# Attention key-tile order (diagonal tiles first) and a double-buffered, unrolled output projection

A Trainium2 kernel in raw Bass, reviewed for correctness before it was run.

## The reference

~~~python
import numpy as np
import jax
import jax.numpy as jnp
def _softmax(x, axis=-1):
    return jax.nn.softmax(x, axis=axis)
def _gelu(x):
    return jax.nn.gelu(x, approximate=True)
def _silu(x):
    return jax.nn.silu(x)
def _sigmoid(x):
    return jax.nn.sigmoid(x)
def _layernorm(x, axis=-1, eps=1e-05):
    m = jnp.mean(x, axis=axis, keepdims=True)
    v = jnp.var(x, axis=axis, keepdims=True)
    return (x - m) / jnp.sqrt(v + eps)
def _scatter_add(tgt, idx, src, axis=0):
    return tgt.at[idx].add(src)
def _segment_sum(src, seg, n):
    return jax.ops.segment_sum(src, seg, n)
kernel_name = 'mk_macaron_d2_jaxref_r8_b5838c'
def setup_inputs(seed: int=0):
    np.random.seed(seed)
    _w = jnp.asarray
    def _L0_attn_setup():
        import jax, jax.numpy as jnp
        import numpy as np
        import math
        N_EMBD = 256
        N_HEADS = 16
        HEAD_DIM = N_EMBD // N_HEADS
        CTX = 256
        def alibi_bias(seq_len: int, n_heads: int) -> jnp.ndarray:
            i = jnp.arange(seq_len)[:, None]
            j = jnp.arange(seq_len)[None, :]
            pos = jnp.where(j <= i, (j - i).astype(jnp.float32), 0.0)
            slopes = 2.0 ** (-8.0 / jnp.arange(1, n_heads + 1, dtype=jnp.float32))
            return slopes[:, None, None] * pos[None, :, :]
        def causal_mask(seq_len: int) -> jnp.ndarray:
            i = jnp.arange(seq_len)[:, None]
            j = jnp.arange(seq_len)[None, :]
            return jnp.where(j > i, -jnp.inf, 0.0).astype(jnp.float32)
        key = jax.random.key(seed)
        k_x, k_qkv, k_o = jax.random.split(key, 3)
        scale = 1.0 / math.sqrt(N_EMBD)
        x = jax.random.normal(k_x, (2, CTX, N_EMBD), dtype=jnp.float32)
        W_qkv = jax.random.normal(k_qkv, (N_EMBD, 3 * N_EMBD), dtype=jnp.float32) * scale
        W_o = jax.random.normal(k_o, (N_EMBD, N_EMBD), dtype=jnp.float32) * scale
        return {'x': x, 'W_qkv': W_qkv, 'W_o': W_o}
    _L0_attn_in = _L0_attn_setup()
    def _L0_ffn_setup():
        import jax, jax.numpy as jnp
        import numpy as np
        GROUP_SIZE = 64
        def ternary_quant(w_fp32, g=GROUP_SIZE):
            w = w_fp32.astype(jnp.bfloat16)
            w_g = w.reshape(-1, g)
            scale = jnp.clip(jnp.mean(jnp.abs(w_g), axis=-1, keepdims=True), 1e-08, None)
            q = jnp.clip(jnp.round(w_g / scale), -1, 1)
            w_hat = (q * scale).reshape(w.shape)
            return w + jax.lax.stop_gradient(w_hat - w)
        def rms_norm(x):
            eps = jnp.finfo(x.dtype).eps.astype(jnp.float32)
            xf = x.astype(jnp.float32)
            inv = jax.lax.rsqrt(jnp.mean(xf * xf, axis=-1, keepdims=True) + eps)
            return (xf * inv).astype(x.dtype)
        key = jax.random.key(seed)
        k1, k2, k3 = jax.random.split(key, 3)
        B, S, D = (2, 256, 256)
        H = 4 * D
        x = jax.random.normal(k1, (B, S, D), dtype=jnp.float32).astype(jnp.bfloat16)
        w_gate_up = jax.random.normal(k2, (2 * H, D), dtype=jnp.float32) * 0.02
        w_proj = jax.random.normal(k3, (D, H), dtype=jnp.float32) * 0.02
        return {'x': x, 'w_gate_up': w_gate_up, 'w_proj': w_proj}
    _L0_ffn_in = _L0_ffn_setup()
    def _L1_attn_setup():
        import jax, jax.numpy as jnp
        import numpy as np
        B, S, E = (2, 256, 256)
        H = 16
        D = E // H
        def _rope(x):
            s, d = (x.shape[1], x.shape[3])
            pos = jnp.arange(s, dtype=jnp.float32)[:, None]
            theta = jnp.repeat(-jnp.arange(0, d, 2, dtype=jnp.float32) / d, 2)
            theta = jnp.power(10000.0, theta)
            angles = pos * theta[None, :]
            cos = jnp.cos(angles)[None, :, None, :]
            sin = jnp.sin(angles)[None, :, None, :]
            x_shift = jnp.stack((-x[..., 1::2], x[..., ::2]), axis=-1).reshape(x.shape)
            return x * cos + x_shift * sin
        key = jax.random.key(seed)
        ks = jax.random.split(key, 9)
        sc = 1.0 / np.sqrt(E)
        return {'x': jax.random.normal(ks[0], (B, S, E), jnp.float32), 'Wq': jax.random.normal(ks[1], (E, E), jnp.float32) * sc, 'bq': jax.random.normal(ks[2], (E,), jnp.float32) * 0.01, 'Wk': jax.random.normal(ks[3], (E, E), jnp.float32) * sc, 'bk': jax.random.normal(ks[4], (E,), jnp.float32) * 0.01, 'Wv': jax.random.normal(ks[5], (E, E), jnp.float32) * sc, 'bv': jax.random.normal(ks[6], (E,), jnp.float32) * 0.01, 'Wo': jax.random.normal(ks[7], (E, E), jnp.float32) * sc, 'bo': jax.random.normal(ks[8], (E,), jnp.float32) * 0.01}
    _L1_attn_in = _L1_attn_setup()
    def _L1_ffn_setup():
        import jax, jax.numpy as jnp
        import numpy as np
        def _sparsify_2to4(h):
            B, S, I = h.shape
            g = h.reshape(B, S, I // 4, 4)
            a = jnp.abs(g)
            _, idx = jax.lax.top_k(a, 2)
            pos = jnp.arange(4)
            mask = (pos == idx[..., 0:1]) | (pos == idx[..., 1:2])
            return (g * mask.astype(g.dtype)).reshape(B, S, I)
        key = jax.random.key(seed)
        k1, k2, k3, k4 = jax.random.split(key, 4)
        B, S, H, I = (4, 256, 256, 1024)
        x = jax.random.normal(k1, (B, S, H), dtype=jnp.float32)
        w_gate = jax.random.normal(k2, (H, I), dtype=jnp.float32) / np.sqrt(H)
        w_up = jax.random.normal(k3, (H, I), dtype=jnp.float32) / np.sqrt(H)
        w_down = jax.random.normal(k4, (I, H), dtype=jnp.float32) / np.sqrt(I)
        return {'x': x, 'w_gate': w_gate, 'w_up': w_up, 'w_down': w_down}
    _L1_ffn_in = _L1_ffn_setup()
    _d = {'L0_attn_x': _L0_attn_in['x'], 'L0_attn_W_qkv': _L0_attn_in['W_qkv'], 'L0_attn_W_o': _L0_attn_in['W_o'], 'L0_ffn_w_gate_up': _L0_ffn_in['w_gate_up'], 'L0_ffn_w_proj': _L0_ffn_in['w_proj'], 'L1_attn_Wq': _L1_attn_in['Wq'], 'L1_attn_bq': _L1_attn_in['bq'], 'L1_attn_Wk': _L1_attn_in['Wk'], 'L1_attn_bk': _L1_attn_in['bk'], 'L1_attn_Wv': _L1_attn_in['Wv'], 'L1_attn_bv': _L1_attn_in['bv'], 'L1_attn_Wo': _L1_attn_in['Wo'], 'L1_attn_bo': _L1_attn_in['bo'], 'L1_ffn_w_gate': _L1_ffn_in['w_gate'], 'L1_ffn_w_up': _L1_ffn_in['w_up'], 'L1_ffn_w_down': _L1_ffn_in['w_down']}
    _x0 = _d['L0_attn_x']
    _d['L0_attn_x'] = jax.random.normal(jax.random.fold_in(jax.random.key(seed), 1), (1, 2048, 256), dtype=_x0.dtype)
    del _x0
    return _d
def reference(L0_attn_x, L0_attn_W_qkv, L0_attn_W_o, L0_ffn_w_gate_up, L0_ffn_w_proj, L1_attn_Wq, L1_attn_bq, L1_attn_Wk, L1_attn_bk, L1_attn_Wv, L1_attn_bv, L1_attn_Wo, L1_attn_bo, L1_ffn_w_gate, L1_ffn_w_up, L1_ffn_w_down):
    def _L0_attn_ref(x, W_qkv, W_o):
        import jax, jax.numpy as jnp
        import numpy as np
        import math
        N_EMBD = 256
        N_HEADS = 16
        HEAD_DIM = N_EMBD // N_HEADS
        CTX = 256
        def alibi_bias(seq_len: int, n_heads: int) -> jnp.ndarray:
            i = jnp.arange(seq_len)[:, None]
            j = jnp.arange(seq_len)[None, :]
            pos = jnp.where(j <= i, (j - i).astype(jnp.float32), 0.0)
            slopes = 2.0 ** (-8.0 / jnp.arange(1, n_heads + 1, dtype=jnp.float32))
            return slopes[:, None, None] * pos[None, :, :]
        def causal_mask(seq_len: int) -> jnp.ndarray:
            i = jnp.arange(seq_len)[:, None]
            j = jnp.arange(seq_len)[None, :]
            return jnp.where(j > i, -jnp.inf, 0.0).astype(jnp.float32)
        bsz, seq_len, n_embd = x.shape
        qkv = jnp.einsum('bsd,de->bse', x, W_qkv)
        q, k, v = jnp.split(qkv, 3, axis=-1)
        def to_heads(t):
            return t.reshape(bsz, seq_len, N_HEADS, HEAD_DIM).transpose(0, 2, 1, 3)
        q, k, v = (to_heads(q), to_heads(k), to_heads(v))
        attn = jnp.einsum('bhqd,bhkd->bhqk', q, k) / math.sqrt(HEAD_DIM)
        attn = attn + alibi_bias(seq_len, N_HEADS)[None] + causal_mask(seq_len)[None, None]
        attn = jax.nn.softmax(attn, axis=-1)
        y = jnp.einsum('bhqk,bhkd->bhqd', attn, v)
        y = y.transpose(0, 2, 1, 3).reshape(bsz, seq_len, n_embd)
        return jnp.einsum('bsd,de->bse', y, W_o)
    def _L0_ffn_ref(x, w_gate_up, w_proj):
        import jax, jax.numpy as jnp
        import numpy as np
        GROUP_SIZE = 64
        def ternary_quant(w_fp32, g=GROUP_SIZE):
            w = w_fp32.astype(jnp.bfloat16)
            w_g = w.reshape(-1, g)
            scale = jnp.clip(jnp.mean(jnp.abs(w_g), axis=-1, keepdims=True), 1e-08, None)
            q = jnp.clip(jnp.round(w_g / scale), -1, 1)
            w_hat = (q * scale).reshape(w.shape)
            return w + jax.lax.stop_gradient(w_hat - w)
        def rms_norm(x):
            eps = jnp.finfo(x.dtype).eps.astype(jnp.float32)
            xf = x.astype(jnp.float32)
            inv = jax.lax.rsqrt(jnp.mean(xf * xf, axis=-1, keepdims=True) + eps)
            return (xf * inv).astype(x.dtype)
        wq_gu = ternary_quant(w_gate_up)
        gu = jnp.einsum('bsd,hd->bsh', x, wq_gu)
        gate, up = jnp.split(gu, 2, axis=-1)
        h = jax.nn.silu(gate) * up
        hn = rms_norm(h)
        wq_p = ternary_quant(w_proj)
        return jnp.einsum('bsh,dh->bsd', hn, wq_p)
    def _L1_attn_ref(x, Wq, bq, Wk, bk, Wv, bv, Wo, bo):
        import jax, jax.numpy as jnp
        import numpy as np
        B, S, E = (2, 256, 256)
        H = 16
        D = E // H
        def _rope(x):
            s, d = (x.shape[1], x.shape[3])
            pos = jnp.arange(s, dtype=jnp.float32)[:, None]
            theta = jnp.repeat(-jnp.arange(0, d, 2, dtype=jnp.float32) / d, 2)
            theta = jnp.power(10000.0, theta)
            angles = pos * theta[None, :]
            cos = jnp.cos(angles)[None, :, None, :]
            sin = jnp.sin(angles)[None, :, None, :]
            x_shift = jnp.stack((-x[..., 1::2], x[..., ::2]), axis=-1).reshape(x.shape)
            return x * cos + x_shift * sin
        b, s, e = x.shape
        xq = (jnp.einsum('bse,fe->bsf', x, Wq) + bq).reshape(b, s, H, D)
        xk = (jnp.einsum('bse,fe->bsf', x, Wk) + bk).reshape(b, s, H, D)
        xv = (jnp.einsum('bse,fe->bsf', x, Wv) + bv).reshape(b, s, H, D)
        xq = _rope(xq)
        xk = _rope(xk)
        scores = jnp.einsum('bqhd,bkhd->bhqk', xq, xk) / jnp.sqrt(jnp.float32(D))
        causal = jnp.triu(jnp.ones((s, s), bool), k=1)
        scores = jnp.where(causal[None, None], -jnp.inf, scores)
        attn = jax.nn.softmax(scores, axis=-1)
        out = jnp.einsum('bhqk,bkhd->bqhd', attn, xv).reshape(b, s, e)
        return jnp.einsum('bse,fe->bsf', out, Wo) + bo
    def _L1_ffn_ref(x, w_gate, w_up, w_down):
        import jax, jax.numpy as jnp
        import numpy as np
        def _sparsify_2to4(h):
            B, S, I = h.shape
            g = h.reshape(B, S, I // 4, 4)
            a = jnp.abs(g)
            _, idx = jax.lax.top_k(a, 2)
            pos = jnp.arange(4)
            mask = (pos == idx[..., 0:1]) | (pos == idx[..., 1:2])
            return (g * mask.astype(g.dtype)).reshape(B, S, I)
        h = jax.nn.silu(jnp.einsum('bsh,hi->bsi', x, w_gate)) * jnp.einsum('bsh,hi->bsi', x, w_up)
        h_sparse = _sparsify_2to4(h)
        return jnp.einsum('bsi,ih->bsh', h_sparse, w_down)
    x = L0_attn_x
    x = x + 0.5 * _L0_ffn_ref(_layernorm(x, axis=-1), L0_ffn_w_gate_up, L0_ffn_w_proj)
    x = x + _L0_attn_ref(_layernorm(x, axis=-1), L0_attn_W_qkv, L0_attn_W_o)
    x = x + 0.5 * _L0_ffn_ref(_layernorm(x, axis=-1), L0_ffn_w_gate_up, L0_ffn_w_proj)
    x = x + 0.5 * _L1_ffn_ref(_layernorm(x, axis=-1), L1_ffn_w_gate, L1_ffn_w_up, L1_ffn_w_down)
    x = x + _L1_attn_ref(_layernorm(x, axis=-1), L1_attn_Wq, L1_attn_bq, L1_attn_Wk, L1_attn_bk, L1_attn_Wv, L1_attn_bv, L1_attn_Wo, L1_attn_bo)
    x = x + 0.5 * _L1_ffn_ref(_layernorm(x, axis=-1), L1_ffn_w_gate, L1_ffn_w_up, L1_ffn_w_down)
    return x
_drawn_inputs = setup_inputs
def setup_inputs(seed=0):
    import zlib
    import numpy as np
    out = dict(_drawn_inputs(seed))
    spreads = {}
    factors = {'L1_attn_bq': 59.876, 'L1_attn_bk': 64.0, 'L1_attn_bv': 5.875, 'L1_attn_bo': 6.016}
    for name, (base, spread) in spreads.items():
        noise = np.random.default_rng([zlib.crc32(name.encode()), seed]).standard_normal(out[name].shape)
        drawn = base * np.exp(spread * noise) if base else spread * noise
        out[name] = jnp.asarray(drawn.astype(out[name].dtype))
    for name, factor in factors.items():
        out[name] = (out[name] * factor).astype(out[name].dtype)
    return out
~~~

## The kernel before

This version passed the check below.

Parts that the change does not touch are left out, as marked.

~~~python
from collections import namedtuple
from contextlib import ExitStack
import numpy as np
import concourse.bass as bass
from concourse import mybir
F32 = mybir.dt.float32
F32R = mybir.dt.float32r
BF16 = mybir.dt.bfloat16
ALU = mybir.AluOpType
ACT = mybir.ActivationFunctionType
AX = mybir.AxisListType
P = 128
TOK = 2048
D = 256
NT = TOK // P
BLK = 512
NB = TOK // BLK
TPB = BLK // P
KD = D // P
HEADS = 16
HD = D // HEADS
HID = 4 * D
NCH = HID // P
GCH = 4
GROUP = 64
HG = 4
NG = HEADS // HG
VW = 32
SROWS = 6 * HD
Q_PARTS = (0, 0, 1, 0, 2, 1)
K_PARTS = (0, 1, 0, 2, 0, 1)
LN_EPS = 1e-5
RMS_EPS = float(np.finfo(np.float32).eps)
NEG = -3.0e38
def ds(a, n):
    return bass.ds(a, n)
def named(g, nc, prefix, names):
    sems = [nc.alloc_semaphore(name=f"{prefix}_{n}") for n in names.split()]
# ... lines 39 to 56 left out
LN_SEMS = "stat aggr var rstd xn tr xhi xlo"
def dve_stats(e, g, s, b):
# ... lines 59 to 66 left out
    e.wait_ge(s.aggr, b + 1)
    e.tensor_scalar(g.var[:, :], g.mv[:, :, 1], LN_EPS, None, ALU.add).then_inc(s.var, 1)
def dve_normalise(e, g, s, b):
    e.wait_ge(s.rstd, b + 1)
    if not is_first(b):
        e.wait_ge(s.tr, b)
    for j in range(TPB):
        ins = e.tensor_scalar(g.xn[:, j, :], g.x[:, ds(b * TPB + j, 1), :].rearrange("p a d -> p (a d)"),
# ... lines 75 to 82 left out
def pe_transpose(e, g, s, b, src, bank=0):
    for k in range(KD):
        for j in range(TPB):
            ins = e.transpose(g.ps[:, bank + k, j * P:(j + 1) * P], src(j, k), g.ident[:, :])
    ins.then_inc(s.tr, 1)
def act_hi(e, g, s, b, bank=0):
    e.wait_ge(s.tr, b + 1)
    for k in range(KD):
        e.activation(g.xh[:, k, :], g.ps[:, bank + k, :], ACT.Copy).then_inc(s.xhi, 1)
def dve_lo(e, g, s, b, bank=0):
    for k in range(KD):
        e.wait_ge(s.xhi, b * KD + k + 1)
        e.tensor_tensor(g.xl[:, k, :], g.ps[:, bank + k, :], g.xh[:, k, :].bitcast(F32), ALU.subtract).then_inc(s.xlo, 1)
def setup_phase(nc, g, a):
    NW = KD * 2 * HID + NCH * D
    C = 512
    with ExitStack() as ctx:
        s = named(g, nc, "set", "cst xin w0 w1 w2 wb ab sums sc big neg mag wh df done misc")
        raw = ctx.enter_context(nc.sbuf_tensor("set_raw", [P, NW], F32))
        wb = ctx.enter_context(nc.sbuf_tensor("set_wb", [P, NW], BF16))
        ab = ctx.enter_context(nc.sbuf_tensor("set_abs", [P, NW], BF16))
        ones = ctx.enter_context(nc.sbuf_tensor("set_ones", [P, P], BF16))
        sc = ctx.enter_context(nc.sbuf_tensor("set_scale", [P, NW], BF16))
        SL = 4
        mag = ctx.enter_context(nc.sbuf_tensor("set_mag", [P, SL, C], BF16))
        what = ctx.enter_context(nc.sbuf_tensor("set_what", [P, SL, C], BF16))
# ... lines 109 to 120 left out
        def _(e):
# ... lines 122 to 125 left out
            for c in range(n):
                cs = slice(c * C, (c + 1) * C)
                e.wait_ge(s.wh, c + 1)
                e.tensor_tensor(what[:, c % SL, :], what[:, c % SL, :], wb[:, cs], ALU.subtract).then_inc(s.df, 1)
                e.wait_ge(s.df, c + 1)
                e.tensor_tensor(g.wt[:, cs], wb[:, cs], what[:, c % SL, :], ALU.add).then_inc(s.done, 1)
            e.wait_ge(s.done, n)
        @block.scalar
        def _(e):
            for c in range(n):
                part = 2 * HID // C
                if c % part == 0:
                    e.wait_ge([s.w0, s.w1, s.w2][c // part], 16)
                e.activation(wb[:, c * C:(c + 1) * C], raw[:, c * C:(c + 1) * C], ACT.Copy).then_inc(s.wb, 1)
                e.wait_ge(s.wb, c + 1)
                e.activation(ab[:, c * C:(c + 1) * C], wb[:, c * C:(c + 1) * C], ACT.Abs).then_inc(s.ab, 1)
        @block.tensor
        def _(e):
            e.wait_ge(s.cst, 17)
            for c in range(n):
# ... lines 146 to 148 left out
                e.matmul(g.ps[:, c % 4, :], ones[:, :], ab[:, c * C:(c + 1) * C],
                         start=True, stop=True).then_inc(s.sums, 1)
        @block.vector
        def _(e):
# ... lines 153 to 156 left out
            for c in range(n):
# ... lines 158 to 171 left out
                e.scalar_tensor_tensor(out=what[:, h, :], in0=what[:, h, :], scalar=-1.0, in1=mag[:, h, :],
                                       op0=ALU.add, op1=ALU.mult).then_inc(s.wh, 1)
def fetch(e, sem, loads):
    for dram, dims, raw in loads:
        e.dma_start(raw.rearrange("p (k n) -> p k n", k=dims[0]), dram).then_inc(sem, 16)
def split_phase(nc, g, name, splits, loads=(), small=()):
    with ExitStack() as ctx:
        s = named(g, nc, name, "w hi lo sm")
        C = 1024
# ... lines 181 to 194 left out
        def _(e):
            for i, c, m in pieces():
                if loads and i == len(splits) - len(loads) and c == 0:
                    e.wait_ge(s.w, 16 * len(loads))
                raw, hi, _ = splits[i]
                e.activation(hi[:, c:c + m], raw[:, c:c + m], ACT.Copy).then_inc(s.hi, 1)
        @block.vector
        def _(e):
            for q, (i, c, m) in enumerate(pieces()):
                raw, hi, lo = splits[i]
                e.wait_ge(s.hi, q + 1)
                e.tensor_tensor(lo[:, c:c + m], raw[:, c:c + m], hi[:, c:c + m].bitcast(F32), ALU.subtract).then_inc(s.lo, 1)
            e.wait_ge(s.lo, q + 1)
def ffn_phase(nc, g, name, ternary, out=None, ahead=()):
# ... lines 209 to 211 left out
    with ExitStack() as ctx:
        s = named(g, nc, name, names)
        def sb(n, shape, dt):
            return ctx.enter_context(nc.sbuf_tensor(f"{name}_{n}", shape, dt))
# ... lines 216 to 241 left out
        def _(e):
            def gate_up(b, c):
# ... lines 244 to 249 left out
                for half in range(2):
                    col = half * HID + c * P
                    for k in range(KD):
                        if c == 0 and half == 0:
                            e.wait_ge(s.xlo, b * KD + k + 1)
                        for q, (w, x) in enumerate(terms):
                            ins = e.matmul(g.ps[:, slots[c] + half, :], w_up[w][:, k, col:col + P], xp[x][:, k, :],
                                           start=k == 0 and q == 0, stop=k == KD - 1 and q == len(terms) - 1)
                ins.then_inc(s.gu, 1)
            def down(b, u):
                e.wait_ge(s.hlo, b * NCH + u * GCH + GCH)
                if u == 0 and not is_first(b):
                    e.wait_ge(s.res, b)
                for j in range(TPB):
                    todo = [(i, w, x) for i in range(GCH) for w, x in terms]
# ... lines 265 to 308 left out
        def _(e):
# ... lines 310 to 315 left out
            def hi(b, c):
                if not ternary:
                    e.wait_ge(s.keep, b * NCH + c + 1)
                if not is_first(b):
                    e.wait_ge(s.dn if c >= GCH else s.dnh, b)
                e.activation(hh[:, c // GCH, c % GCH, :], hs[:, c // GCH, c % GCH, :], ACT.Copy).then_inc(s.hhi, 1)
            def side(b, c):
                n = b * NCH + c
# ... lines 324 to 356 left out
        def _(e):
# ... lines 358 to 364 left out
            def lo(b, c):
                e.wait_ge(s.hhi, b * NCH + c + 1)
                e.tensor_tensor(hl[:, c // GCH, c % GCH, :], h32[:, c // GCH, c % GCH, :],
                                hh[:, c // GCH, c % GCH, :].bitcast(F32), ALU.subtract).then_inc(s.hlo, 1)
            PAIRS = [(0, 1), (0, 2), (0, 3), (1, 2), (1, 3), (2, 3)]
            def choose(b, u, i):
# ... lines 371 to 377 left out
                elif i == 2:
# ... lines 379 to 381 left out
                    e.tensor_tensor(rank[:, 2, :], win[:, 5, :], win[:, 1, :], ALU.subtract)
                    e.tensor_tensor(rank[:, 3, :], win[:, 2, :], win[:, 4, :], ALU.add).then_inc(s.sum, 1)
                else:
                    e.wait_ge(s.sum, un + 1)
                    e.tensor_tensor(rank[:, 0, :], rank[:, 0, :], win[:, 2, :], ALU.add)
                    e.tensor_tensor(rank[:, 1, :], rank[:, 1, :], win[:, 0, :], ALU.subtract)
                    e.tensor_tensor(rank[:, 2, :], rank[:, 2, :], win[:, 3, :], ALU.subtract)
                    e.tensor_tensor(rank[:, 3, :], rank[:, 3, :], win[:, 5, :], ALU.add).then_inc(s.rank, 1)
                    e.wait_ge(s.rank, un + 1)
                    for m, (bound, op) in enumerate([(1.5, ALU.is_gt), (0.5, ALU.is_gt), (-0.5, ALU.is_gt), (1.5, ALU.is_lt)]):
                        e.scalar_tensor_tensor(out=ab[:, u, m, :], in0=rank[:, m, :], scalar=bound, in1=h32[:, u, m, :],
                                               op0=op, op1=ALU.mult).then_inc(s.keep, 1)
            def mean_squares(b):
                e.wait_ge(s.sqs, b + 1)
                e.tensor_scalar(ms[:, :], g.ps[:, 4, 0:TPB], 4.0 / HID, 4.0 * RMS_EPS, ALU.mult, ALU.add).then_inc(s.ms, 1)
            def residual(b):
                if ternary:
                    e.wait_ge(s.inv, b + 1)
                e.wait_ge(s.dn, b + 1)
                for j in range(TPB):
                    xt = g.x[:, ds(b * TPB + j, 1), :].rearrange("p a d -> p (a d)")
                    ins = e.scalar_tensor_tensor(out=xt, in0=g.ps[:, 6 + j // 2, (j % 2) * D:(j % 2 + 1) * D],
                                                 scalar=inv[:, j:j + 1] if ternary else 0.5, in1=xt, op0=ALU.mult, op1=ALU.add)
                ins.then_inc(s.res, 1)
            def body(b):
                for c in range(NCH):
# ... lines 408 to 438 left out
            residual(NB - 1)
            e.wait_ge(s.res, NB)
        @block.gpsimd
        def _(e):
            def lo(b, c):
                e.wait_ge(s.hhi, b * NCH + c + 1)
                e.tensor_tensor(hl[:, c // GCH, c % GCH, :], hs[:, c // GCH, c % GCH, :],
                                hh[:, c // GCH, c % GCH, :].bitcast(F32), ALU.subtract).then_inc(s.hlo, 1)
            def sum_squares(b, u):
                for i in range(1, GCH):
                    n = b * NCH + u * GCH + i
                    e.wait_ge(s.sq, n + 1)
                    if i == 1:
                        if u == 0 and not is_first(b):
                            e.wait_ge(s.sqs, b)
                        e.tensor_tensor(ssq[:, u, :], sq[:, 0, :], sq[:, 1, :], ALU.add).then_inc(s.sqc, 2)
                    else:
                        e.wait_ge(s.sqc, n)
                        e.tensor_tensor(ssq[:, u, :], ssq[:, u, :], sq[:, i % 2, :], ALU.add).then_inc(s.sqc, 1)
            def inverse(b):
                e.wait_ge(s.ms, b + 1)
# ... lines 460 to 481 left out
        if out is not None:
            @block.sync
            def _(e):
                for b in range(NB):
                    e.wait_ge(s.res, b + 1)
                    e.dma_start(out.rearrange("(t p) d -> p t d", p=P)[:, b * TPB:(b + 1) * TPB, :],
                                g.x[:, b * TPB:(b + 1) * TPB, :]).then_inc(s.out, 16)
# ... lines 489 to 494 left out
def qkv_phase(nc, g, name, rope, a):
    names = LN_SEMS + " qk p0 r1 p1 p2 v vev vtab vinit cp0 cp1 cp2 cp3 vd kl" + (" za zc tab" if rope else "")
    with ExitStack() as ctx:
        s = named(g, nc, name, names)
        def sb(n, shape, dt):
            return ctx.enter_context(nc.sbuf_tensor(f"{name}_{n}", shape, dt))
        g.xh, g.xl = sb("xh", [P, KD, BLK], F32R), sb("xl", [P, KD, BLK], F32R)
        g.xn = sb("xn", [P, TPB, D], F32)
        NM = 4
# ... lines 504 to 514 left out
        def _(e):
# ... lines 516 to 518 left out
            def body(b):
                e.wait_ge(s.xlo, b * KD + KD)
                for m in range(NM):
                    if rope and not (is_first(b) and m < 2):
# ... lines 523 to 550 left out
        def _(e):
            def second_part(b, m):
                e.wait_ge(s.r1, b * NM + m + 1)
                e.activation(parts[:, m, 1, :], z[:, m, :], ACT.Copy).then_inc(s.p1, 1)
            def body(b):
                for m in range(NM):
# ... lines 557 to 562 left out
                    if not is_first(b):
                        e.wait_ge(cp[m], 16 * b)
                    e.activation(parts[:, m, 0, :], z[:, m, :] if rope else g.ps[:, 2 + m, :], ACT.Copy).then_inc(s.p0, 1)
                second_part(b, NM - 1)
                for v in range(2):
# ... lines 568 to 573 left out
                    e.activation(vst[:, 2 * v:2 * v + 2, :, 0:HD],
                                 g.ps[:, 6 + v, :].rearrange("p (j h d) -> p j h d", j=2, d=HD), ACT.Copy).then_inc(s.vev, 1)
                if not is_last(b):
                    act_hi(e, g, s, b + 1)
# ... lines 578 to 580 left out
        def _(e):
            def rotate(b, m):
# ... lines 583 to 587 left out
                e.scalar_tensor_tensor(out=z[:, m, :], in0=g.ps[:, slot, :], scalar=g.bqk[:, m:m + 1], in1=cs[:, 0, :],
                                       op0=ALU.add, op1=ALU.mult).then_inc(s.za, 1)
                if not (is_first(b) and m < 2):
                    e.wait_ge(s.zc, n - 1)
                e.scalar_tensor_tensor(out=zb[:, m % 2, :], in0=g.ps[:, slot + 1, :], scalar=g.bqk[:, NM + m:NM + m + 1],
                                       in1=cs[:, 1, :], op0=ALU.add, op1=ALU.mult).then_inc(s.za, 1)
            def remainder(b, m):
                e.wait_ge(s.p0, b * NM + m + 1)
                e.tensor_tensor(z[:, m, :], z[:, m, :] if rope else g.ps[:, 2 + m, :], parts[:, m, 0, :],
                                ALU.subtract).then_inc(s.r1, 1)
            def body(b):
                for m in range(NM):
# ... lines 600 to 619 left out
        def _(e):
            e.memset(vst[:, :, :, HD + 1:VW], 0.0)
            e.memset(vst[:, :, :, HD:HD + 1], 1.0).then_inc(s.vinit, 1)
            def third_part(b, m):
                e.wait_ge(s.p1, b * NM + m + 1)
                e.tensor_tensor(parts[:, m, 2, :], z[:, m, :], parts[:, m, 1, :], ALU.subtract).then_inc(s.p2, 1)
            def body(b):
                for m in range(NM):
                    if rope:
                        e.wait_ge(s.za, 2 * (b * NM + m + 1))
                        e.tensor_tensor(z[:, m, :], z[:, m, :], zb[:, m % 2, :], ALU.add).then_inc(s.zc, 1)
                    if m:
                        third_part(b, m - 1)
# ... lines 633 to 638 left out
        def _(e):
            def tables(b):
                for t in range(2):
                    e.dma_start(cs[:, t, :], a["rope"][t, :, ds(b * BLK, BLK)]).then_inc(s.tab, 16)
            def load_k(b):
                for c in range(NM // 2, NM):
                    e.wait_ge(cp[c], 16 * b + 16)
                for sec in range(6):
                    e.dma_start(g.kt[sec * HD:(sec + 1) * HD, :, ds(b * BLK, BLK)],
                                a["qk_scratch"][K_PARTS[sec], 1, :, ds(b * BLK, BLK)].rearrange("(h d) t -> d h t", d=HD)).then_inc(s.kl, 16)
            if rope:
                tables(0)
            e.dma_start(g.kt[SROWS:krows, :, :], a["kx"][0:krows - SROWS]).then_inc(s.vtab, 16)
            for b in range(NB):
                for m in range(NM):
# ... lines 654 to 670 left out
def attention_phase(nc, g, name, a, qx):
    names = "ql qrest vl0 vl1 vl2 vl3 amm mx cfin cp ct ctc cdma st ex pv ose ot ri y"
    with ExitStack() as ctx:
        s = named(g, nc, name, names)
        def sb(n, shape, dt):
            return ctx.enter_context(nc.sbuf_tensor(f"{name}_{n}", shape, dt))
# ... lines 677 to 684 left out
        crem = sb("crem", [P, HG, TPB], F32)
        crow = sb("crow", [P, TPB, 3 * HG], BF16)
        ctt = sb("ct", [3 * HG, BLK], BF16)
        osb = sb("o", [P, BLK], F32)
        rinv = sb("rinv", [P, TPB, HG], F32)
        vl = [s.vl0, s.vl1, s.vl2, s.vl3]
        psb = g.ps[:, 5, :].bitcast(BF16)
        ps_o = g.ps[:, 4, :].rearrange("p (t c) -> p t c", t=TPB)
        mask = g.cst[:, P:P + BLK]
        QLOAD = 7 * 16
        def n_units(qb, hg):
            return sum(NG * TPB * (q + 1) for q in range(qb)) + hg * (TPB * (qb + 1))
        def n_max(qb, hg):
            return sum(NG * HG * TPB * (q + 1) for q in range(qb)) + hg * (HG * TPB * (qb + 1))
        def step(qb, hg):
            return NG * qb + hg
        def very_first(qb, hg):
            return qb == 0 and isinstance(hg, int) and hg == 0
        def steps(eng, body):
            for qb in range(NB):
                later = (qb + 1,) if qb < NB - 1 else (None,)
                if qb:
                    with eng.Fori(0, NG - 2) as hg:
                        body(qb, hg, qb, hg + 1, qb, hg + 2)
                else:
                    body(0, 0, 0, 1, 0, 2)
                    body(0, 1, 0, 2, 0, 3)
                body(qb, NG - 2, qb, NG - 1, later[0], 0)
                body(qb, NG - 1, later[0], 0, later[0], 1)
        def key_tiles(qb):
            diagonal = [(TPB * qb + r, r * P) for r in range(TPB)]
            full = [(t, 0) for t in range(TPB * qb)]
            if not qb:
                return diagonal
            order = [diagonal[0]]
            for r in range(TPB - 1):
                order += [full[r], diagonal[TPB - 1 - r]]
            return order + full[TPB - 1:]
        def chunk_uses(qb, j):
            return [u for u, (kt, _) in enumerate(key_tiles(qb)) if kt // TPB == j]
        def row_unit(qb):
            return TPB * (qb + 1) - (4 if qb else 3)
        def row_place(qb):
            return 2 + 3 * (row_unit(qb) + 1)
        def early_items(qb):
            return 0 if qb is None else HG * TPB * (qb + 1) // 5
        def max_done(qb, nqb, at):
            if nqb is None:
                return 0
            n, early = HG * TPB * (nqb + 1), early_items(nqb)
            return min(n, early + -(-(n - early) * at // (row_place(qb) - (4 if qb else 2))))
        def max_early(qb, aqb, at):
            places = 3 * TPB * (qb + 1) - row_place(qb)
            return max(0, -(-early_items(aqb) * (at - row_place(qb)) // places))
        def max_items(qb):
            return [(h, t, c) for h in range(HG) for t in range(TPB) for c in range(qb + 1)]
        block = ctx.enter_context(nc.Block())
        @block.tensor
        def _(e):
            def max_product(qb, hg, k, item):
                h, t, c = item
                n = n_max(qb, hg)
                if k == 2 and not very_first(qb, hg):
                    e.wait_ge(s.ctc, step(qb, hg))
                if k == 0:
                    if qb == 0 and not very_first(qb, hg):
                        e.wait_ge(s.qrest, QLOAD)
                    else:
                        e.wait_ge(s.ql, QLOAD * (NG * (qb - 1) + hg + 2) if qb else QLOAD)
                if k >= 3:
                    e.wait_ge(s.mx, n + k - 2)
                w = BLK if c < qb else (t + 1) * P
                e.matmul(g.ps[:, 5 + (k + 1) % 3, 0:w], qt[:, ds(hg * HG + h, 1), t * P:(t + 1) * P].rearrange("p a t -> p (a t)"),
                         g.kt[0:krows, ds(hg * HG + h, 1), c * BLK:c * BLK + w].rearrange("p a t -> p (a t)"),
                         start=True, stop=True).then_inc(s.amm, 1)
            def scores(qb, hg, u, pair):
                kt, off = key_tiles(qb)[u]
                un = n_units(qb, hg) + u
                if u == 0 and pair == 0:
                    e.wait_ge(s.cdma, 16 * (step(qb, hg) + 1))
                if not (qb == 0 and isinstance(hg, int) and hg == 0 and u == 0):
                    e.wait_ge(s.ex, 2 * un - 1 + pair)
                for x in range(2):
                    h = 2 * pair + x
                    if kt >= TPB * qb:
                        e.matmul(g.ps[:, h, off:off + P], g.identb[:, :], g.later[:, :], start=True, stop=False,
                                 skip_group_check=True)
                    ins = e.matmul(g.ps[:, h, off:BLK], g.kt[0:krows, ds(hg * HG + h, 1), kt * P:(kt + 1) * P].rearrange("p a t -> p (a t)"),
                                   qt[:, ds(hg * HG + h, 1), off:BLK].rearrange("p a t -> p (a t)"),
                                   start=kt < TPB * qb, stop=True, skip_group_check=kt >= TPB * qb)
                ins.then_inc(s.st, 1)
            def values(qb, hg, u):
                kt, off = key_tiles(qb)[u]
                tiles = TPB * (qb + 1)
                un = n_units(qb, hg) + u
                e.wait_ge(s.ex, 2 * un + 2)
                j = kt // TPB
                if u == chunk_uses(qb, j)[0]:
                    e.wait_ge(vl[j], 16 * (step(qb, hg) - NG * j + 1))
                if u == 0 and not very_first(qb, hg):
                    e.wait_ge(s.y, step(qb, hg))
                for h in range(HG):
                    ins = e.matmul(g.ps[h * VW:(h + 1) * VW, 4, off:BLK], vg[:, kt, h * VW:(h + 1) * VW],
                                   pr[:, u % 2, h, off:BLK], start=u == 0, stop=qb == 0 or u == tiles - 1, skip_group_check=True)
                ins.then_inc(s.pv, 1)
            def maxima_rows(qb, hg):
                e.wait_ge(s.cfin, step(qb, hg) + 1)
                for t in range(TPB):
                    ins = e.transpose(psb[0:3 * HG, t * P:(t + 1) * P], crow[:, t, :], g.identb[:, :])
                ins.then_inc(s.ct, 1)
            def output(st):
                e.wait_ge(s.ose, st)
                for t in range(TPB):
                    ins = e.transpose(ps_o[:, t, :], osb[:, t * P:(t + 1) * P], g.ident[:, :])
                ins.then_inc(s.ot, 1)
            def body(qb, hg, nqb, nhg, aqb, ahg):
                tiles = TPB * (qb + 1)
                done = early_items(nqb)
                early = 0
                def advance(at):
                    nonlocal done, early
                    for k in range(done, max_done(qb, nqb, at)):
                        max_product(nqb, nhg, k, max_items(nqb)[k])
                        done = k + 1
                    for k in range(early, max_early(qb, aqb, at)):
                        max_product(aqb, ahg, k, max_items(aqb)[k])
                        early = k + 1
                at = 0
                for u in range(-1, tiles):
# ... lines 814 to 824 left out
                    if u == row_unit(qb) and nqb is not None:
                        maxima_rows(nqb, nhg)
            for k, item in enumerate(max_items(0)):
                max_product(0, 0, k, item)
            maxima_rows(0, 0)
# ... lines 830 to 834 left out
        def _(e):
            def maxima(qb, hg, first, end):
                n = n_max(qb, hg)
                for k, (h, t, c) in list(enumerate(max_items(qb)))[first:end]:
# ... lines 839 to 848 left out
                    else:
                        e.tensor_tensor_reduce(out=junk[:, t, 0:w], in0=src, in1=mask[:, BLK - w:BLK], scale=1.0, scalar=NEG,
                                               op0=ALU.add, op1=ALU.max, accum_out=dst).then_inc(s.mx, 1)
            def finish_maxima(qb, hg):
                e.wait_ge(s.mx, n_max(qb, hg) + HG * TPB * (qb + 1))
                st = step(qb, hg)
                e.tensor_reduce(cneg[:, :, :].rearrange("p h t -> p (h t)"), mp[:, :, 0:qb + 1], AX.X, ALU.max,
                                negate=True).then_inc(s.cp, 1)
                e.wait_ge(s.cp, 4 * st + 1)
                if not very_first(qb, hg):
# ... lines 859 to 861 left out
                e.wait_ge(s.cp, 4 * st + 2)
                e.tensor_tensor(crem[:, :, :], cneg[:, :, :], cr[:, 0], ALU.subtract).then_inc(s.cp, 1)
                e.wait_ge(s.cp, 4 * st + 3)
                e.tensor_copy(cr[:, 1], crem[:, :, :]).then_inc(s.cp, 1)
                e.wait_ge(s.cp, 4 * st + 4)
                e.tensor_tensor(cr[:, 2], crem[:, :, :], cr[:, 1], ALU.subtract).then_inc(s.cfin, 1)
            def normalise(st):
                e.wait_ge(s.ot, st)
                po = ps_o.rearrange("p t (h w) -> p t h w", h=HG)
                e.reciprocal(rinv[:, :, :], po[:, :, :, HD]).then_inc(s.ri, 1)
                e.wait_ge(s.ri, st)
                yv = g.y[:, ds((st - 1) * TPB, TPB), :].rearrange("p t (h d) -> p t h d", h=HG)
# ... lines 874 to 889 left out
            steps(e, body)
            normalise(NG * NB)
            e.wait_ge(s.y, NG * NB)
        @block.scalar
        def _(e):
            def rows(qb, hg):
                st = step(qb, hg)
                e.wait_ge(s.ct, st + 1)
                if not very_first(qb, hg):
                    e.wait_ge(s.cdma, 16 * st)
                e.activation(ctt[:, :], psb[0:3 * HG, 0:BLK], ACT.Copy).then_inc(s.ctc, 1)
            def body(qb, hg, nqb, nhg, aqb, ahg):
                for u, (kt, off) in enumerate(key_tiles(qb)):
                    un = n_units(qb, hg) + u
                    for pair in range(2):
# ... lines 905 to 907 left out
                        e.activation(pr[:, u % 2, 2 * pair:2 * pair + 2, off:BLK], g.ps[:, 2 * pair:2 * pair + 2, off:BLK],
                                     ACT.Exp, scale=HD ** -0.5).then_inc(s.ex, 1)
                    if u == row_unit(qb) + 1 and nqb is not None:
                        rows(nqb, nhg)
                e.wait_ge(s.pv, n_units(qb, hg) + TPB * (qb + 1))
                if not very_first(qb, hg):
                    e.wait_ge(s.ot, step(qb, hg))
                e.activation(osb[:, :], g.ps[:, 4, :], ACT.Copy).then_inc(s.ose, 1)
            rows(0, 0)
            steps(e, body)
        @block.sync
        def _(e):
            def load_q(qb, hg, n, loaded):
                for sec in range(6):
                    e.dma_start(qt[sec * HD:(sec + 1) * HD, ds(hg, n), :],
                                a["qk_scratch"][Q_PARTS[sec], 0, ds(hg * HD, n * HD), qb * BLK:(qb + 1) * BLK]
                                .rearrange("(h d) t -> d h t", d=HD)).then_inc(loaded, 16)
                e.dma_start(qt[SROWS:krows, ds(hg, n), :], qx[0:xrows, ds(hg, n), qb * BLK:(qb + 1) * BLK]).then_inc(loaded, 16)
            def load_v(j, hg):
                e.dma_start(vg[:, j * TPB:(j + 1) * TPB, :],
                            a["v_scratch"][:, j * TPB:(j + 1) * TPB, ds(hg * HG * VW, HG * VW)]).then_inc(vl[j], 16)
            def rows(qb, hg):
                e.wait_ge(s.ctc, step(qb, hg) + 1)
                e.dma_start(qt[SROWS:SROWS + 3, ds(hg * HG, HG), :], ctt[:, :]).then_inc(s.cdma, 16)
            def body(qb, hg, nqb, nhg):
                st = step(qb, hg)
                if nqb is not None:
                    order = [nqb] + list(range(nqb))
                    for j in order:
                        if j <= qb:
                            used = chunk_uses(qb, j)[-1] + 1
                            if used == TPB * (qb + 1):
                                rows(nqb, nhg)
                            e.wait_ge(s.pv, n_units(qb, hg) + used)
                        load_v(j, nhg)
                if qb < NB - 1:
                    e.wait_ge(s.st, 2 * n_units(qb, hg) + 2 * TPB * (qb + 1))
                    e.wait_ge(s.ql, QLOAD * (st + 1))
                    if st == 1:
                        e.wait_ge(s.qrest, QLOAD)
                    load_q(qb + 1, hg * HG, HG, s.ql)
            load_v(0, 0)
            load_q(0, 0, HG, s.ql)
            load_q(0, HG, HEADS - HG, s.qrest)
            rows(0, 0)
            for st in range(NB * NG):
                last = st == NB * NG - 1
                body(st // NG, st % NG, None if last else (st + 1) // NG, None if last else (st + 1) % NG)
            e.wait_ge(s.cdma, 16 * NG * NB)
def project_phase(nc, g, name, bias):
    with ExitStack() as ctx:
        s = named(g, nc, name, "tr xhi xlo o res")
        def sb(n, shape, dt):
            return ctx.enter_context(nc.sbuf_tensor(f"{name}_{n}", shape, dt))
        g.xh, g.xl = sb("xh", [P, KD, BLK], F32R), sb("xl", [P, KD, BLK], F32R)
        wo = [t[:, :].rearrange("p (k n) -> p k n", k=KD) for t in (g.wo_h, g.wo_l)]
        xp = [g.xh, g.xl]
        block = ctx.enter_context(nc.Block())
        @block.tensor
        def _(e):
            def transposes(b):
                yv = g.y[:, :, :].rearrange("p (b a t) c -> p b a t c", b=NB, a=NG)
                for a in range(NG):
                    k, r = a // (NG // KD), a % (NG // KD) * HG * HD
                    for j in range(TPB):
                        ins = e.matmul(g.ps[r:r + HG * HD, k, j * P:(j + 1) * P], yv[:, b, a, j, :], g.ident[:, :],
                                       start=True, stop=True)
                ins.then_inc(s.tr, 1)
            for b in range(NB):
                if b:
                    e.wait_ge(s.xlo, b * KD)
                transposes(b)
                e.wait_ge(s.xlo, b * KD + KD)
                if b:
                    e.wait_ge(s.res, b)
                for j in range(TPB):
                    todo = [(k, w, x) for k in range(KD) for w, x in [(0, 0), (0, 1), (1, 0)]]
                    for q, (k, w, x) in enumerate(todo):
                        ins = e.matmul(g.ps[:, 4 + j, 0:D], xp[x][:, k, j * P:(j + 1) * P], wo[w][:, k, :],
                                       start=q == 0, stop=not bias and q == len(todo) - 1)
                    if bias:
                        ins = e.matmul(g.ps[:, 4 + j, 0:D], g.one_row[:, :], g.brow[:, D:2 * D], start=False, stop=True)
                    ins.then_inc(s.o, 1)
        @block.scalar
        def _(e):
            with e.Fori(0, NB) as b:
                act_hi(e, g, s, b)
        @block.vector
        def _(e):
            with e.Fori(0, NB) as b:
                dve_lo(e, g, s, b)
                for j in range(TPB):
                    e.wait_ge(s.o, b * TPB + j + 1)
                    xt = g.x[:, ds(b * TPB + j, 1), :].rearrange("p a d -> p (a d)")
                    ins = e.tensor_tensor(xt, g.ps[:, 4 + j, 0:D], xt, ALU.add)
                ins.then_inc(s.res, 1)
            e.wait_ge(s.res, NB)
def build(nc, a, out):
    with ExitStack() as ctx:
        def sb(n, shape, dt, c=ctx):
            return c.enter_context(nc.sbuf_tensor(n, shape, dt))
        g = Shared()
        g.sems = []
        g.ps = ctx.enter_context(nc.psum_tensor("psum", [P, 8, 512], F32))
        g.x = sb("x_resident", [P, NT, D], F32)
        g.cst = sb("consts", [P, 3 * P + BLK], F32)
        g.ident = g.cst[:, 0:P]
        g.identb, g.later = sb("identb", [P, P], BF16), sb("later", [P, P], BF16)
        g.mhalf, g.one_col, g.one_row = sb("mhalf", [P, TPB], F32), sb("one_col", [P, 1], F32), sb("one_row", [1, P], F32)
        g.stats, g.mv = sb("stats", [P, TPB, 6], F32), sb("mv", [P, TPB, 2], F32)
        g.var, g.rstd, g.fence = sb("var", [P, TPB], F32), sb("rstd", [P, TPB], F32), sb("fence", [P, 4], F32)
        g.y = sb("y", [P, NB * NG * TPB, HG * HD], F32)
        raw = g.y[:, :, :].rearrange("p a c -> p (a c)")
        def kmajor(ap):
            return ap.rearrange("(k p) n -> p k n", p=P)
        def attention_loads(rope):
            n = KD * (5 if rope else 3) * D
            names = ("w_qkv1", "w_o1") if rope else ("w_qkv", "w_o")
            return [(kmajor(a[names[0]]), (KD, n // KD), raw[:, 0:n]), (kmajor(a[names[1]]), (KD, D), raw[:, n:n + KD * D])]
        def attention(name, rope):
            with ExitStack() as c:
                g.krows = SROWS + (3 if rope else 3 + 12)
                n = KD * (5 if rope else 3) * D
                g.wo_h, g.wo_l = sb(f"{name}_wo_h", [P, KD * D], F32R, c), sb(f"{name}_wo_l", [P, KD * D], F32R, c)
                if rope:
                    g.bqk, g.brow = sb("bqk", [P, 8], F32, c), sb("brow", [1, 2 * D], F32, c)
                with ExitStack() as c2:
                    g.kt = sb(f"{name}_kt", [g.krows, HEADS, TOK], BF16, c2)
                    with ExitStack() as c3:
                        g.wqkv_h, g.wqkv_l = sb(f"{name}_wqkv_h", [P, n], F32R, c3), sb(f"{name}_wqkv_l", [P, n], F32R, c3)
                        split_phase(nc, g, f"{name}_w", [(raw[:, 0:n], g.wqkv_h, g.wqkv_l),
# ... lines 1039 to 1043 left out
        gate_up_load = (kmajor(a["w_gu1"]), (KD, 2 * HID), raw)
        with ExitStack() as c:
            g.wt = sb("w_ternary", [P, KD * 2 * HID + NCH * D], F32R, c)
            setup_phase(nc, g, a)
            ffn_phase(nc, g, "ffn0a", True, ahead=attention_loads(False))
            attention("l0", False)
            ffn_phase(nc, g, "ffn0b", True, ahead=[gate_up_load])
        recycle(nc, g)
        with ExitStack() as c:
            g.wgu_h, g.wgu_l = sb("wgu_h", [P, KD * 2 * HID], F32R, c), sb("wgu_l", [P, KD * 2 * HID], F32R, c)
            g.wdn_h, g.wdn_l = sb("wdn_h", [P, NCH * D], F32R, c), sb("wdn_l", [P, NCH * D], F32R, c)
# ... lines 1055 to 1061 left out
def shape_constants():
# ... lines 1063 to 1091 left out
    rope = np.stack([np.tile(np.cos(angle).T, (P // HD, 1)), np.tile((np.sin(angle) * sign).T, (P // HD, 1))])
    return {"consts": consts, "kx": kx.astype(bf), "qx_alibi": qx.astype(bf), "qx_rope": np.zeros((3, HEADS, TOK), bf),
            "rope": rope.astype(f32)}
def kernel(**inputs):
# ... lines 1096 to 1119 left out
    a = {n: nc.dram_tensor(f"in_{n}", v.shape, _mybir.dt.from_np(v.dtype), kind="ExternalInput").ap() for n, v in arrays.items()}
    a["qk_scratch"] = nc.dram_tensor("qk_scratch", (3, 2, D, TOK), BF16, kind="Internal").ap()
    a["v_scratch"] = nc.dram_tensor("v_scratch", (P, NT, HEADS * VW), F32, kind="Internal").ap()
    out = nc.dram_tensor("out_x", (TOK, D), _mybir.dt.float32, kind="ExternalOutput").ap()
# ... lines 1124 to 1127 left out
~~~

## The change

The attention phase now visits the four diagonal key tiles of a query block first and the full tiles after them. That makes each value chunk a contiguous run of four units and lets `chunk_uses` be replaced by arithmetic. The projection phase gets two buffers for the split attention output and two pairs of PSUM banks, so the tensor engine can transpose block b+1 before it projects block b. The residual semaphore now counts per token tile, so each output bank is released on its own.

~~~diff
--- before.py
+++ after.py
@@ -711,18 +711,9 @@
                     body(0, 1, 0, 2, 0, 3)
                 body(qb, NG - 2, qb, NG - 1, later[0], 0)
                 body(qb, NG - 1, later[0], 0, later[0], 1)
         def key_tiles(qb):
-            diagonal = [(TPB * qb + r, r * P) for r in range(TPB)]
-            full = [(t, 0) for t in range(TPB * qb)]
-            if not qb:
-                return diagonal
-            order = [diagonal[0]]
-            for r in range(TPB - 1):
-                order += [full[r], diagonal[TPB - 1 - r]]
-            return order + full[TPB - 1:]
-        def chunk_uses(qb, j):
-            return [u for u, (kt, _) in enumerate(key_tiles(qb)) if kt // TPB == j]
+            return [(TPB * qb + r, r * P) for r in range(TPB)] + [(t, 0) for t in range(TPB * qb)]
         def row_unit(qb):
             return TPB * (qb + 1) - (4 if qb else 3)
         def row_place(qb):
             return 2 + 3 * (row_unit(qb) + 1)
@@ -765,22 +756,22 @@
                 if not (qb == 0 and isinstance(hg, int) and hg == 0 and u == 0):
                     e.wait_ge(s.ex, 2 * un - 1 + pair)
                 for x in range(2):
                     h = 2 * pair + x
-                    if kt >= TPB * qb:
+                    if u < TPB:
                         e.matmul(g.ps[:, h, off:off + P], g.identb[:, :], g.later[:, :], start=True, stop=False,
                                  skip_group_check=True)
                     ins = e.matmul(g.ps[:, h, off:BLK], g.kt[0:krows, ds(hg * HG + h, 1), kt * P:(kt + 1) * P].rearrange("p a t -> p (a t)"),
                                    qt[:, ds(hg * HG + h, 1), off:BLK].rearrange("p a t -> p (a t)"),
-                                   start=kt < TPB * qb, stop=True, skip_group_check=kt >= TPB * qb)
+                                   start=u >= TPB, stop=True, skip_group_check=u < TPB)
                 ins.then_inc(s.st, 1)
             def values(qb, hg, u):
                 kt, off = key_tiles(qb)[u]
                 tiles = TPB * (qb + 1)
                 un = n_units(qb, hg) + u
                 e.wait_ge(s.ex, 2 * un + 2)
-                j = kt // TPB
-                if u == chunk_uses(qb, j)[0]:
+                if u % TPB == 0:
+                    j = kt // TPB
                     e.wait_ge(vl[j], 16 * (step(qb, hg) - NG * j + 1))
                 if u == 0 and not very_first(qb, hg):
                     e.wait_ge(s.y, step(qb, hg))
                 for h in range(HG):
@@ -934,9 +925,9 @@
                 if nqb is not None:
                     order = [nqb] + list(range(nqb))
                     for j in order:
                         if j <= qb:
-                            used = chunk_uses(qb, j)[-1] + 1
+                            used = TPB if j == qb else TPB + TPB * (j + 1)
                             if used == TPB * (qb + 1):
                                 rows(nqb, nhg)
                             e.wait_ge(s.pv, n_units(qb, hg) + used)
                         load_v(j, nhg)
@@ -958,51 +949,65 @@
     with ExitStack() as ctx:
         s = named(g, nc, name, "tr xhi xlo o res")
         def sb(n, shape, dt):
             return ctx.enter_context(nc.sbuf_tensor(f"{name}_{n}", shape, dt))
-        g.xh, g.xl = sb("xh", [P, KD, BLK], F32R), sb("xl", [P, KD, BLK], F32R)
+        yh, yl = sb("yh", [P, 2, KD, BLK], F32R), sb("yl", [P, 2, KD, BLK], F32R)
         wo = [t[:, :].rearrange("p (k n) -> p k n", k=KD) for t in (g.wo_h, g.wo_l)]
-        xp = [g.xh, g.xl]
+        yp = [yh, yl]
         block = ctx.enter_context(nc.Block())
         @block.tensor
         def _(e):
+            yv = g.y[:, :, :].rearrange("p (b a t) c -> p b a t c", b=NB, a=NG)
             def transposes(b):
-                yv = g.y[:, :, :].rearrange("p (b a t) c -> p b a t c", b=NB, a=NG)
+                if b >= 2:
+                    e.wait_ge(s.xlo, (b - 1) * KD)
                 for a in range(NG):
                     k, r = a // (NG // KD), a % (NG // KD) * HG * HD
                     for j in range(TPB):
-                        ins = e.matmul(g.ps[r:r + HG * HD, k, j * P:(j + 1) * P], yv[:, b, a, j, :], g.ident[:, :],
-                                       start=True, stop=True)
+                        ins = e.matmul(g.ps[r:r + HG * HD, 2 * (b % 2) + k, j * P:(j + 1) * P], yv[:, b, a, j, :],
+                                       g.ident[:, :], start=True, stop=True)
                 ins.then_inc(s.tr, 1)
-            for b in range(NB):
-                if b:
-                    e.wait_ge(s.xlo, b * KD)
-                transposes(b)
+            def project(b):
                 e.wait_ge(s.xlo, b * KD + KD)
-                if b:
-                    e.wait_ge(s.res, b)
                 for j in range(TPB):
+                    if b:
+                        e.wait_ge(s.res, (b - 1) * TPB + j + 1)
                     todo = [(k, w, x) for k in range(KD) for w, x in [(0, 0), (0, 1), (1, 0)]]
                     for q, (k, w, x) in enumerate(todo):
-                        ins = e.matmul(g.ps[:, 4 + j, 0:D], xp[x][:, k, j * P:(j + 1) * P], wo[w][:, k, :],
+                        ins = e.matmul(g.ps[:, 4 + j, 0:D], yp[x][:, b % 2, k, j * P:(j + 1) * P], wo[w][:, k, :],
                                        start=q == 0, stop=not bias and q == len(todo) - 1)
                     if bias:
                         ins = e.matmul(g.ps[:, 4 + j, 0:D], g.one_row[:, :], g.brow[:, D:2 * D], start=False, stop=True)
                     ins.then_inc(s.o, 1)
+            transposes(0)
+            for b in range(NB):
+                if b < NB - 1:
+                    transposes(b + 1)
+                project(b)
         @block.scalar
         def _(e):
-            with e.Fori(0, NB) as b:
-                act_hi(e, g, s, b)
+            for b in range(NB):
+                e.wait_ge(s.tr, b + 1)
+                if b >= 2:
+                    e.wait_ge(s.o, (b - 1) * TPB)
+                for k in range(KD):
+                    e.activation(yh[:, b % 2, k, :], g.ps[:, 2 * (b % 2) + k, :], ACT.Copy).then_inc(s.xhi, 1)
         @block.vector
         def _(e):
-            with e.Fori(0, NB) as b:
-                dve_lo(e, g, s, b)
+            def low_parts(b):
+                for k in range(KD):
+                    e.wait_ge(s.xhi, b * KD + k + 1)
+                    e.tensor_tensor(yl[:, b % 2, k, :], g.ps[:, 2 * (b % 2) + k, :], yh[:, b % 2, k, :].bitcast(F32),
+                                    ALU.subtract).then_inc(s.xlo, 1)
+            low_parts(0)
+            for b in range(NB):
+                if b < NB - 1:
+                    low_parts(b + 1)
                 for j in range(TPB):
                     e.wait_ge(s.o, b * TPB + j + 1)
-                    xt = g.x[:, ds(b * TPB + j, 1), :].rearrange("p a d -> p (a d)")
-                    ins = e.tensor_tensor(xt, g.ps[:, 4 + j, 0:D], xt, ALU.add)
-                ins.then_inc(s.res, 1)
-            e.wait_ge(s.res, NB)
+                    xt = g.x[:, b * TPB + j, :]
+                    e.tensor_tensor(xt, g.ps[:, 4 + j, 0:D], xt, ALU.add).then_inc(s.res, 1)
+            e.wait_ge(s.res, NB * TPB)
 def build(nc, a, out):
     with ExitStack() as ctx:
         def sb(n, shape, dt, c=ctx):
             return c.enter_context(nc.sbuf_tensor(n, shape, dt))
~~~

## The check

The check is the build for the chip, then a run in the instruction-level simulator with its race detector on. The run must end, and the outputs must be finite and agree with the reference within bounds. The ways it can end:

A. it passes
B. a data race: two accesses to the same memory (SBUF, PSUM or DRAM) that nothing orders, a PSUM bank conflict among them
C. a semaphore race: a wait that different increments can meet, or an increment or clear that is not ordered with a wait and can change what the wait sees
D. deadlock or hang: instructions wait on each other for ever, whether the build finds the cycle, the simulator stops, or the run times out
E. NaN or inf turns up in an output or on the way
F. wrong values: finite, but they differ from the reference by more than the check allows
G. a read of memory that was never written or still holds another tile's data, or an access out of bounds
H. the build refuses the kernel: no space, an operand or instruction that the hardware rules do not allow, or a check of the builder such as low-precision accumulation
I. the chip stops the program with an error

## The review, before the run

**Projection: PSUM banks 0 to 3.** `transposes(b)` writes banks `2 * (b % 2) + k`. Blocks 0 and 2 share banks 0 and 1; blocks 1 and 3 share 2 and 3. Reuse is guarded by `e.wait_ge(s.xlo, (b - 1) * KD)`. For b=2 that is 2, both low parts of block 0; for b=3 it is 4. Each low part waits on its `xhi`, so ScalarE's reads are also finished. ScalarE reads bank k+1 while VectorE reads bank k, and neighbouring blocks use different pairs, so no bank conflict appears.

**Projection: banks 4 to 7.** `project(b)` waits for `s.res >= (b - 1) * TPB + j + 1` before it writes bank `4 + j`. VectorE now increments `res` once per tile, so that value means tile j of block b-1 has been read. The last wait, `NB * TPB` = 16, matches 16 increments.

**Projection: `yh` and `yl`.** ScalarE rewrites `yh[:, b % 2]` after `s.o >= (b - 1) * TPB`. This is 4 for b=2 and 8 for b=3, exactly the end of `project(b - 2)`. VectorE writes `yl` for block b+1 after the residual loop of block b-1, which waited for `s.o` = b*TPB, and after the matching `xhi`. Both writers are ordered behind the last reader.

**Projection: deadlock.** This place deserves the least trust, because three engines are skewed differently.
- TensorE runs T0 T1 P0 T2 P1 T3 P2 P3.
- ScalarE runs A0 A1 A2 A3.
- VectorE runs L0 L1 R0 L2 R1 L3 R2 R3.
- P0 needs L0, and R0 needs P0.
- L2 needs A2, which needs T2 and P0.
- P1 needs L1 and R0, neither of which waits for T3.
- A3 needs T3 and `o` = 8 from P1.
- P2 needs L2 and R1, and P3 needs L3 and R2.

Every edge points backwards, so there is no cycle. Each semaphore has one incrementing engine, so no wait can be met by a foreign increment.

**Projection: space and names.** The two tensors take 8 KiB per partition each, 16 KiB against 8 KiB before. Even if `kt` (64 KiB) were still live beside the layer-1 weights (48 KiB), `x` and `y`, the total would stay near 171 KiB. `g.xh` is no longer set here, but `ffn0a` runs before any attention phase, so the FFN must allocate its own; `qkv_phase` visibly does.

**Attention: tile kinds.** Units 0 to 3 are exactly the tiles with `kt >= TPB * qb`, so `u < TPB` equals the old test. The mask matmul still starts the bank, and the score matmul accumulates on its columns. Unit 0 has offset 0, so `start=u == 0` in `values` initialises all 512 columns in each head's quadrant. For qb >= 1 the last unit is a full tile, so the stop covers every column. `pr` is read only over `off:BLK`, which is what the exponential wrote.

**Attention: value chunks.** First uses fall at u=0 (chunk qb) and u=4+4j (chunk j), so `u % TPB == 0` fires once per chunk. The thresholds are `TPB` for chunk qb and `TPB + TPB * (j + 1)` otherwise. For qb=3 the waits on `pv` are 4, 8, 12, 16, each one past the last use. A chunk is never overwritten early.

**Attention: row transfer.** `used == TPB * (qb + 1)` holds once per step: at j=0 for qb=0, and at j=qb-1 otherwise. On a transition to qb+1 the later j=qb threshold is 4, already met. `rows` is therefore called once, and still before the wait for the final unit. The `cdma` count stays at 16 per step.

**Other points.** Maxima scheduling, bank 5 sharing and query reloads depend on unit counts, which do not change. Rounding differs only through accumulation order. The transposes fill both 64-partition halves and all 512 columns of each bank, so there is no unwritten read.

Chances: A 93%, B 2%, C 1%, D 1%, E 0.5%, F 1%, G 0.5%, H 1%, I 0%.

Forecast: A

## The result

The version passed the check.

## Which parts matter

Each of these was run through the same check:

- the change without its part at lines 769 to 774 (from `if kt >= TPB * qb:`) of the kernel before: passed the check
- the change without its part at lines 968 to 969 (from `def transposes(b):`) of the kernel before: passed the check

## Why

**Key-tile order and mask.** The new list puts tiles `TPB * qb + r` at units 0 to 3 and full tiles from unit 4. So `u < TPB` and the old `kt >= TPB * qb` select the same units. The run that kept the old test passed, as this equality predicts. Had the old interleaved order stayed, `u < TPB` would for qb >= 1 have masked full tiles and left diagonal ones unmasked (not run).

**Value chunks.** Chunk qb is used in units 0 to 3, and chunk j below qb in units 4+4j to 7+4j. The line `used = TPB if j == qb else TPB + TPB * (j + 1)` is one past the last use in each case. For qb=1 it gives 4 for chunk 1 and 8 for chunk 0; for qb=3 the order 3, 0, 1, 2 gives 4, 8, 12, 16. Dropping the leading `TPB` would allow chunk 0 at qb=1 to be reloaded after `pv` reached 4 units, while units 4 to 7 still read it (not run). The same numbers make `used == TPB * (qb + 1)` true once in each step that has a successor, so with the opening `rows(0, 0)` there is one `rows` call, and 16 on `cdma`, for each step.

**Value accumulation.** Unit 0 is the diagonal tile with offset 0, so `start=u == 0` covers all 512 columns of each head's quadrant before narrower tiles add to them.

**Projection banks 0 to 3.** Two waits on `s.xlo` order their reuse. One is the added `e.wait_ge(s.xlo, (b - 1) * KD)` in `transposes`. The other is `e.wait_ge(s.xlo, b * KD + KD)` in `project`. TensorE runs T0 T1 P0 T2 P1 T3 P2 P3, so `project(b - 2)` stands before `transposes(b)` and already waits for (b-1)*KD: 2 before T2, 4 before T3. The run without the added wait passed, which agrees. Because each low part waits on `xhi`, this also covers ScalarE's reads.

**Projection banks 4 to 7.** `res` now rises once per tile, and `e.wait_ge(s.res, (b - 1) * TPB + j + 1)` asks for exactly tile j of block b-1. Keeping the old `e.wait_ge(s.res, b)` with the new increments would let P1 write banks 5 to 7 after the first residual alone, while VectorE could still be reading them (not run). The closing wait of 16 matches 4 blocks of 4 tiles.

**`yh` and `yl`.** ScalarE rewrites a half of `yh` after `s.o` reaches (b-1)*TPB, the end of `project(b - 2)`. By code order it is also behind that work through `s.tr`, since T(b) follows P(b-2) on TensorE, and the Trainium skill, "TensorE: Matmul & The Clock Gate", says matmuls complete in program order. Whether the check accepts the version without the `s.o` wait was not run. VectorE rewrites `yl` for block b+1 after the residuals of block b-1, which waited for every `s.o` of that block.

**No cycle.** P0 needs L0, L1 needs A1, and R0 needs P0. T2 stands behind P0 on TensorE, and its own wait asks for no more than L0. A2 needs T2 and P0, L2 needs A2, and P1 needs L1 and R0. T3 needs L1, and A3 needs T3 and P1. The last blocks repeat the pattern, so every wait points to earlier work.

**Not settled.** The two partial runs show that the old mask test and the omission of one wait are acceptable to this check. They do not show which other waits are load-bearing, nor whether either change saves time.

## On a chip

Nothing shown ran on a chip. The Trainium skill, "PSUM — Partial Sum Buffer", says that two engines in one bank and quadrant at once raise an error and may return wrong data. The code's waits order these accesses, but chip timing and the chip's rounding of these matmuls are untested here.

## The review in hindsight

The forecast was right. The deciding steps were the concrete schedules: "T0 T1 P0 T2 P1 T3 P2 P3" for TensorE with the matching ScalarE and VectorE lists, and the `pv` thresholds 4, 8, 12, 16 set against the new tile order.

One attribution was incomplete. The review wrote "Reuse is guarded by `e.wait_ge(s.xlo, (b - 1) * KD)`" which is true, but it did not name the second wait that holds banks 0 to 3. The run without the added line passed. The review's own schedule puts P0 before T2 and P1 before T3, and `project` waits for `b * KD + KD`, which is 2 and 4, the very same values. Comparing the two waits would have shown the added one to be redundant before any run. The conclusion about safety was unaffected.

## What to carry to other kernels

When a change reorders a list of tiles, recompute the first and last use of each buffer by unit number and compare every threshold with it. When a semaphore goes from one increment per block to one per tile, recheck every wait on it, including the closing one. When a pipeline is skewed, write out each engine's order first: an earlier wait on the same engine can already give the ordering that a new wait seems to provide, as the run without the added `xlo` wait bears out.
